# A change to a kernel

A Trainium2 kernel in raw Bass. Each change is traced through the code before it is run; then its result is given, and at the end why.

## The inputs

From the reference program:

~~~python
kernel_name = 'mk_xattn_seq_d4_seqx_r4_9c9aa0'
~~~

The reference program's inputs, by name, type and shape:

~~~text
x: float32 [8, 100, 512]
ctx_2048: float32 [8, 361, 512]
mask_BxS2_ik0: int32 [8, 361]
mask_Bx1xSxS2_ff0: float32 [8, 1, 100, 361]
L0_xattn_q_w: float32 [512, 512]
L0_xattn_q_b: float32 [512]
L0_xattn_kv_w: float32 [512, 1024]
L0_xattn_kv_b: float32 [1024]
L0_xattn_out_w: float32 [512, 512]
L0_xattn_out_b: float32 [512]
L0_xattn_postnorm_w: float32 [512]
L0_xattn_mlp_w1: float32 [512, 2048]
L0_xattn_mlp_b1: float32 [2048]
L0_xattn_mlp_w2: float32 [2048, 512]
L0_xattn_mlp_b2: float32 [512]
L1_xattn_ln1_w: float32 [512]
L1_xattn_ln1_b: float32 [512]
L1_xattn_ln2_w: float32 [512]
L1_xattn_ln2_b: float32 [512]
L1_xattn_maa_x: float32 [512]
L1_xattn_maa_w: float32 [512]
L1_xattn_maa_k: float32 [512]
L1_xattn_maa_v: float32 [512]
L1_xattn_maa_r: float32 [512]
L1_xattn_maa_g: float32 [512]
L1_xattn_maa_w1: float32 [512, 160]
L1_xattn_maa_w2: float32 [5, 32, 512]
L1_xattn_time_decay: float32 [512]
L1_xattn_decay_w1: float32 [512, 64]
L1_xattn_decay_w2: float32 [64, 512]
L1_xattn_faaaa: float32 [32, 16, 1]
L1_xattn_Wr: float32 [512, 512]
L1_xattn_Wk: float32 [512, 512]
L1_xattn_Wv: float32 [512, 512]
L1_xattn_Wg: float32 [512, 512]
L1_xattn_Wo: float32 [512, 512]
L1_xattn_gn_w: float32 [512]
L1_xattn_gn_b: float32 [512]
L1_xattn_fmaa_k: float32 [512]
L1_xattn_fmaa_r: float32 [512]
L1_xattn_fWk: float32 [512, 512]
L1_xattn_fWr: float32 [512, 512]
L1_xattn_fWv: float32 [512, 512]
L2_xattn_ln1_scale: float32 [512]
L2_xattn_ln1_offset: float32 [512]
L2_xattn_wq1: float32 [512, 2048]
L2_xattn_bq1: float32 [2048]
L2_xattn_wk1: float32 [512, 2048]
L2_xattn_bk1: float32 [2048]
L2_xattn_wv1: float32 [512, 2048]
L2_xattn_bv1: float32 [2048]
L2_xattn_wo1: float32 [2048, 512]
L2_xattn_bo1: float32 [512]
L2_xattn_bias_k1: float32 [1, 1, 16, 128]
L2_xattn_bias_v1: float32 [1, 1, 16, 128]
L2_xattn_ln2_scale: float32 [512]
L2_xattn_ln2_offset: float32 [512]
L2_xattn_wq2: float32 [512, 2048]
L2_xattn_bq2: float32 [2048]
L2_xattn_wk2: float32 [512, 2048]
L2_xattn_bk2: float32 [2048]
L2_xattn_wv2: float32 [512, 2048]
L2_xattn_bv2: float32 [2048]
L2_xattn_wo2: float32 [2048, 512]
L2_xattn_bo2: float32 [512]
L2_xattn_bias_k2: float32 [1, 1, 16, 128]
L2_xattn_bias_v2: float32 [1, 1, 16, 128]
L2_xattn_ln_mlp_scale: float32 [512]
L2_xattn_ln_mlp_offset: float32 [512]
L2_xattn_w_fc1: float32 [512, 2048]
L2_xattn_b_fc1: float32 [2048]
L2_xattn_w_fc2: float32 [2048, 512]
L2_xattn_b_fc2: float32 [512]
L3_xattn_Wq: float32 [512, 512]
L3_xattn_bq: float32 [512]
L3_xattn_Wk: float32 [512, 128]
L3_xattn_bk: float32 [128]
L3_xattn_Wv: float32 [512, 128]
L3_xattn_bv: float32 [128]
L3_xattn_Wo: float32 [512, 512]
L3_xattn_bo: float32 [512]
L3_xattn_gamma: float32 [512]
L3_xattn_beta: float32 [512]
~~~

## The kernel

This version passes the check below. Parts that the changes do not touch are left out, as marked.

~~~python
from contextlib import ExitStack
import concourse.bass as bass
from concourse import mybir
F32 = mybir.dt.float32
F32R = mybir.dt.float32r
I32 = mybir.dt.int32
ALU = mybir.AluOpType
ACT = mybir.ActivationFunctionType
AX = mybir.AxisListType
P = 128
B, L, D = 8, 100, 512
S = 361
# ... lines 13 to 145 left out
def layer0_attention(nc, k, ins, ctx, attT):
# ... lines 147 to 150 left out
    RING = 8
    TURN, ATTEND = 3, 4
# ... lines 153 to 171 left out
    BANKS = 2
# ... lines 173 to 175 left out
    with ExitStack() as own:
# ... lines 177 to 183 left out
        mask_add = [sb(f"mask_add{s}", [L, N0]) for s in range(2)]
# ... lines 185 to 193 left out
        probs = [sb(f"probs{i}", [L, N0]) for i in range(RING)]
# ... lines 195 to 198 left out
        work = [own.enter_context(nc.psum_tensor(f"work{i}", [P, 512], F32)) for i in range(BANKS)]
        ps_scores = [own.enter_context(nc.psum_tensor(f"scores{i}", [P, 512], F32)) for i in range(QUAD0)]
# ... lines 201 to 214 left out
        keys_done, keys_copied = sem("l0_keys_done"), sem("l0_keys_copied")
        values_done, values_copied = sem("l0_values_done"), sem("l0_values_copied")
# ... lines 217 to 220 left out
        shifted = sem("l0_shifted")
# ... lines 222 to 228 left out
        def bank(kind, b, j):
            return work[number[kind, b, j] % BANKS]
        def wait_evacuated(eng, kind, b, j):
# ... lines 232 to 235 left out
            elif kind == "k":
                eng.wait_ge(keys_copied, KT * b + j + 1)
            else:
                eng.wait_ge(values_copied, NT0 * b + j + 1)
# ... lines 240 to 279 left out
        def _(pool):
            k.sems.clear_ended(pool)
            pool.memset(hcat[:, 3, :], 0.0).then_inc(padded, 1)
            for h in range(HEADS):
                pool.wait_ge(inverted, h + 1)
                p, column_ = probs[h % RING], h % (2 * H0)
# ... lines 286 to 288 left out
        def _(pe):
# ... lines 290 to 324 left out
            def scores(b, m):
                s, h = b % 2, b * H0 + m * QUAD0
                pe.wait_ge(q_copied, b + 1)
                pe.wait_ge(keys_copied, KT * b + m + 1)
                for i in range(QUAD0):
                    if h + i >= QUAD0:
                        pe.wait_ge(shifted, h + i - QUAD0 + 1)
                    rows = slice(DH0 * i, DH0 * (i + 1))
                    pe.matmul(ps_scores[i][0:L, 0:N0], qT[s][rows, m, :], keysT[s][rows, m, :], start=True, stop=True
                              ).then_inc(scored, 1)
            def turn(h):
# ... lines 336 to 338 left out
                for j in range(NT0):
                    mm = pe.transpose(ps_probsT[0:T0, j * L:(j + 1) * L], probs[h % RING][:, j * T0:(j + 1) * T0],
                                      k.ident[0:L, 0:L])
                mm.then_inc(turned, 1)
            def attend(b, m):
                h = b * H0 + m * QUAD0
                if m == 0:
                    pe.wait_ge(values_copied, NT0 * (b + 1))
# ... lines 347 to 358 left out
            for g in range(HEADS + ATTEND):
# ... lines 360 to 364 left out
                if 0 <= g - TURN < HEADS:
                    turn(g - TURN)
                for u in units[1:]:
                    unit(*u)
                h = g - ATTEND
# ... lines 370 to 372 left out
        def _(act):
            def evacuate(kind, b, j):
# ... lines 375 to 382 left out
                elif kind == "k":
# ... lines 384 to 386 left out
                    act.activation(keysT[s][:, j, :], src[:, 0:N0], ACT.Identity, scale=1.0 / DH0,
                                   bias=keys_bias[:, j:j + 1]).then_inc(keys_copied, 1)
# ... lines 389 to 403 left out
            for g in range(HEADS + ATTEND):
                if g < HEADS:
                    act.wait_ge(shifted, g + 1)
                    column_ = g % (2 * H0)
                    act.activation(probs[g % RING][:], probs[g % RING][:], ACT.Exp, scale=-1.0,
                                   bias=neg_max[:, column_:column_ + 1], accum_out=sums[:, column_:column_ + 1]
                                   ).then_inc(exped, 1)
                h = g - TURN
# ... lines 412 to 416 left out
                h = g - ATTEND
# ... lines 418 to 423 left out
        def _(dve):
            def evacuate(kind, b, j):
# ... lines 426 to 436 left out
                elif kind == "v":
# ... lines 438 to 440 left out
                    dve.tensor_tensor(values[s][:, j, :], src[0:T0, :], v_bias[0:T0, 1:2 * D:2], ALU.add
                                      ).then_inc(values_copied, 1)
            def build_mask(b):
                dve.wait_ge(mask_loaded, 16 * (b + 1))
                if b >= 2:
                    dve.wait_ge(shifted, H0 * (b - 1))
                dve.tensor_scalar(mask_add[b % 2][:, 0:S], mask_i[:], 0, MASKED, ALU.is_equal, ALU.mult
# ... lines 448 to 461 left out
            for s in range(2):
                dve.memset(mask_add[s][:, S:S + L], 0.0)
                last = dve.memset(mask_add[s][:, S + L:N0], MASKED)
# ... lines 465 to 476 left out
            for g in range(HEADS + ATTEND):
                if g < HEADS:
# ... lines 479 to 484 left out
                    dve.tensor_tensor_reduce(probs[g % RING][:], ps_scores[g % QUAD0][0:L, 0:N0], mask_add[b % 2][:],
                                             -1.0, 3e38, ALU.add, ALU.min, neg_max[:, column_:column_ + 1]
                                             ).then_inc(shifted, 1)
                if 1 <= g <= HEADS:
                    invert(g - 1)
                h = g - TURN
# ... lines 491 to 514 left out
        before = self.first[stage] + j - len(self.banks)
# ... lines 516 to 529 left out
def psum_banks(nc, ctx, name, n):
    return [ctx.enter_context(nc.psum_tensor(f"{name}{i}", [P, 512], F32)) for i in range(n)]
# ... lines 532 to 564 left out
def statistics_semaphores(nc, k, ctx):
    k.stat_sem = {n: ctx.enter_context(nc.semaphore(f"norm_{n}")) for n in
                  ("summed", "aggregated", "shifted", "inverted", "normed")}
    k.norms = 0
def norm_half_dve(dve, k, src, dst, stats, eps, half, n):
# ... lines 570 to 581 left out
    dve.tensor_scalar(stats.shifted[:, r], stats.mean_var[:, r, 1], eps, None, ALU.add).then_inc(sem["shifted"], 1)
# ... lines 583 to 587 left out
def invert_half_pool(pool, k, stats, half, n):
    r = slice(4 * half, 4 * half + 4)
    pool.wait_ge(k.stat_sem["shifted"], n + 1)
    pool.tensor_tensor(stats.inverse[:, r], stats.shifted[:, r], k.minus_half[0:L, 0:4], ALU.pow
                       ).then_inc(k.stat_sem["inverted"], 1)
def norm_stats(nc, ctx, name):
    def sb(what, shape):
        return ctx.enter_context(nc.sbuf_tensor(f"{name}_{what}", shape, F32))
# ... lines 596 to 598 left out
    stats.shifted = sb("shifted", [L, B])
    stats.inverse = sb("inverse", [L, B])
    return stats
def norm_features(nc, k, ctx, name, dst, scale, offset, eps, split=None, state=None, add_row=None):
# ... lines 603 to 606 left out
    with ExitStack() as own:
# ... lines 608 to 610 left out
        tiles = Tiles(k, name, psum_banks(nc, own, f"{name}_ps", 8), [("T", 2 * KT, "ad")])
# ... lines 612 to 658 left out
def mlp(nc, k, ctx, name, hT, w1, w2, bias1, func):
# ... lines 660 to 668 left out
    with ExitStack() as own:
# ... lines 670 to 675 left out
        banks = psum_banks(nc, own, f"{name}_ps", UP)
        sums = psum_banks(nc, own, f"{name}_sums", KT)
        ps_token = psum_banks(nc, own, f"{name}_token", 1)
# ... lines 679 to 837 left out
def layer0_output(nc, k, ins, ctx, attT, split):
    with ExitStack() as own:
# ... lines 840 to 851 left out
        tiles = Tiles(k, "l0o", psum_banks(nc, own, "l0o_ps", 8),
# ... lines 853 to 957 left out
def layer1_mixing(nc, k, ins, ctx, xa, T):
    with ExitStack() as own:
# ... lines 960 to 985 left out
        tiles = Tiles(k, "l1m", psum_banks(nc, own, "l1m_ps", 8), stages)
# ... lines 987 to 1255 left out
def layer1_output(nc, k, ins, ctx, T, yT):
    with ExitStack() as own:
# ... lines 1258 to 1267 left out
        tiles = Tiles(k, "l1o", psum_banks(nc, own, "l1o_ps", 8),
# ... lines 1269 to 1319 left out
                tiles.wait_out(pool, "own", [j])
# ... lines 1321 to 1334 left out
                tiles.wait_filled(dve, "own", j)
                dve.tensor_tensor(tile_of(square, j), tiles.bank("own", j)[:, 0:HALF], tile_of(T["v"], j), ALU.mult
                                  ).then_inc(tiles.emptied["d"], 1)
# ... lines 1338 to 1350 left out
def layer1_channel_mix(nc, k, ins, ctx, xc):
    with ExitStack() as own:
# ... lines 1353 to 1365 left out
        tiles = Tiles(k, "l1c", psum_banks(nc, own, "l1c_ps", 8),
# ... lines 1367 to 1471 left out
def layer2_attention(nc, k, ins, ctx, layer, hT):
    w = {n: ins[f"L2_xattn_{n}{layer}"] for n in WEIGHTS2}
    W = G2 * DH2
    with ExitStack() as own:
# ... lines 1476 to 1492 left out
        probs = [sb(f"p{i}", [L, N2]) for i in range(4)]
# ... lines 1494 to 1498 left out
        work = psum_banks(nc, own, f"work2_{layer}_", 3)
        ps_scores = psum_banks(nc, own, f"scores2_{layer}_", 2)
        ps_turned = psum_banks(nc, own, f"turned2_{layer}_", 2)
        ps_o = psum_banks(nc, own, f"o2_{layer}_", 1)[0]
# ... lines 1503 to 1535 left out
        assert TILES2 % len(work) == 0
        def bank(*tile):
            return work[ROUND_TILES.index(tile) % len(work)]
# ... lines 1539 to 1558 left out
        def _(pool):
# ... lines 1560 to 1563 left out
            for i in range(4):
                last = pool.memset(probs[i][:, N2 - 1:N2], 0.0)
# ... lines 1566 to 1580 left out
        def _(pe):
# ... lines 1582 to 1584 left out
            with pe.Fori(0, N_GROUPS) as group:
                with pe.Fori(0, HALVES) as half:
                    r = HALVES * group + half
                    def start_tile(*tile):
                        wait_copied(pe, r, ROUND_TILES.index(tile) - len(work))
# ... lines 1590 to 1592 left out
                    def keys(c, j):
# ... lines 1594 to 1612 left out
                    def scores(x):
# ... lines 1614 to 1620 left out
                        pe.matmul(ps_scores[x % 2][0:L, 0:KEYS2], qT[:, j, c * L:(c + 1) * L], keysT[c % 2][:, j, :],
                                  start=True, stop=True).then_inc(scored, 1)
                    def turn(x):
                        pe.wait_ge(scaled, at(r, UNITS, x))
                        pe.wait_ge(turned_copied, at(r, UNITS, x - 2))
                        for n in range(NT2):
                            mm = pe.transpose(ps_turned[x % 2][0:T2, n * L:(n + 1) * L],
                                              probs[x % 4][:, n * T2:(n + 1) * T2], k.ident[0:L, 0:L])
# ... lines 1629 to 1659 left out
                    for j in range(G2):
                        keys(0, j)
                        if j < NT2:
                            value_tile(0, j)
                    for x in range(UNITS + 1):
# ... lines 1665 to 1667 left out
                        if c + 1 < QUAD:
                            keys(c + 1, j)
# ... lines 1670 to 1679 left out
        def _(act):
# ... lines 1681 to 1687 left out
            with act.Fori(0, N_GROUPS) as group:
# ... lines 1689 to 1697 left out
                with act.Fori(0, HALVES) as half:
# ... lines 1699 to 1711 left out
                    for x in range(UNITS + 1):
                        c, j = unit_of(x)
                        if x < UNITS:
                            act.wait_ge(maxed, at(r, UNITS, x))
                            act.wait_ge(turned, at(r, UNITS, x - 4))
                            act.activation(probs[x % 4][:, 0:KEYS2], ps_scores[x % 2][0:L, 0:KEYS2], ACT.Exp,
# ... lines 1718 to 1727 left out
        def _(dve):
# ... lines 1729 to 1735 left out
            with dve.Fori(0, N_GROUPS) as group:
# ... lines 1737 to 1741 left out
                with dve.Fori(0, HALVES) as half:
# ... lines 1743 to 1762 left out
                    for x in range(UNITS + 1):
                        c, j = unit_of(x)
                        if x < UNITS:
                            dve.wait_ge(scored, at(r, UNITS, x))
                            dve.tensor_reduce(neg_max[:, x:x + 1], ps_scores[x % 2][0:L, 0:KEYS2], AX.X, ALU.max,
# ... lines 1768 to 1771 left out
                            p = probs[x % 4][:, 0:KEYS2]
# ... lines 1773 to 1784 left out
            hT = Split(own, nc, f"l2_hT{layer}", [P, KT, B * L])
            with ExitStack() as inner:
                whole = inner.enter_context(nc.sbuf_tensor(f"l2_whole{layer}", [P, KT, B * L], F32))
                norm_features(nc, k, ctx, f"l2ln{layer}", whole,
                              f"L2_xattn_ln{layer}_scale", f"L2_xattn_ln{layer}_offset", 1e-5, split=hT,
                              add_row=ins[f"L2_xattn_bo{layer}"])
            layer2_attention(nc, k, ins, ctx, layer, hT)
    with ExitStack() as own:
        hT = Split(own, nc, "l2_hTm", [P, KT, B * L])
        with ExitStack() as inner:
            whole = inner.enter_context(nc.sbuf_tensor("l2_whole_m", [P, KT, B * L], F32))
            norm_features(nc, k, ctx, "l2lnm", whole, "L2_xattn_ln_mlp_scale", "L2_xattn_ln_mlp_offset", 1e-5,
                          split=hT, add_row=ins["L2_xattn_b_fc2"])
        mlp(nc, k, ctx, "l2mlp", hT, ins["L2_xattn_w_fc1"], ins["L2_xattn_w_fc2"], "L2_xattn_b_fc1", ACT.Gelu)
H3, KV3, Q3, DH3 = 32, 8, 4, 16
T3, NT3 = 121, 3
N3 = T3 * NT3
def layer3_queries(nc, k, ins, ctx, queries):
    with ExitStack() as own:
        own.callback(k.sems.end_phase)
        Wq = own.enter_context(nc.sbuf_tensor("Wq3", [P, KT, D], F32))
        Wq_grouped = own.enter_context(nc.sbuf_tensor("Wq3_grouped", [P, KT, Q3, P], F32))
        xT = own.enter_context(nc.sbuf_tensor("xT3", [P, KT, B * L], F32))
        whole = own.enter_context(nc.sbuf_tensor("queries_whole", [P, Q3, B * L], F32))
        tiles = Tiles(k, "l3q", psum_banks(nc, own, "l3q_ps", 8),
                      [("xT", 2 * KT, "ad"), ("q", HALVES * Q3, "da")])
        loaded = k.sems.take("l3q_loaded")
        grouped = k.sems.take("l3q_grouped")
        rounded = k.sems.take("l3q_rounded")
        block = own.enter_context(nc.Block())
        @block.sync
        def _(sp):
            load_features(sp, Wq, ins["L3_xattn_Wq"], loaded)
        @block.gpsimd
        def _(pool):
            k.sems.clear_ended(pool)
        @block.tensor
        def _(pe):
            turn_tokens(pe, k, tiles, "xT", k.X, lambda b: None)
            pe.wait_ge(grouped, KT)
            for half in range(HALVES):
                tiles.wait_out(pe, "xT", range(half * KT, (half + 1) * KT))
                for g in range(Q3):
                    j = half * Q3 + g
                    tiles.wait_free(pe, "q", j)
                    for t in range(KT):
                        mm = pe.matmul(tiles.bank("q", j)[:, 0:HALF], Wq_grouped[:, t, g, :], half_tokens(xT, t, half),
                                       start=(t == 0), stop=(t == KT - 1))
                    mm.then_inc(tiles.filled, 1)
        @block.scalar
        def _(act):
            for j in tiles.mine("a", "xT"):
                tiles.wait_filled(act, "xT", j)
                act.activation(half_tokens(xT, j % KT, j // KT), tiles.bank("xT", j)[:, 0:HALF], ACT.Copy
                               ).then_inc(tiles.emptied["a"], 1)
            for j in tiles.mine("a", "q"):
                tiles.wait_filled(act, "q", j)
                act.activation(half_tokens(whole, j % Q3, j // Q3), tiles.bank("q", j)[:, 0:HALF], ACT.Identity,
                               bias=column(k, "L3_xattn_bq", j % Q3)).then_inc(tiles.emptied["a"], 1)
            round_tiles(act, tiles, "q", queries, whole, rounded)
        @block.vector
        def _(dve):
            for j in tiles.mine("d", "xT"):
                tiles.wait_filled(dve, "xT", j)
                dve.tensor_copy(half_tokens(xT, j % KT, j // KT), tiles.bank("xT", j)[:, 0:HALF]
                                ).then_inc(tiles.emptied["d"], 1)
            dve.wait_ge(loaded, 16)
            for t in range(KT):
                dve.tensor_copy(Wq_grouped[:, t].rearrange("p g (v d) -> p g v d", v=KV3),
                                Wq[:, t, :].rearrange("p (v g d) -> p g v d", v=KV3, g=Q3)).then_inc(grouped, 1)
            for j in tiles.mine("d", "q"):
                tiles.wait_filled(dve, "q", j)
                dve.tensor_scalar(half_tokens(whole, j % Q3, j // Q3), tiles.bank("q", j)[:, 0:HALF],
                                  column(k, "L3_xattn_bq", j % Q3), None, ALU.add).then_inc(tiles.emptied["d"], 1)
            split_tiles(dve, queries, whole, rounded)
def layer3_attention(nc, k, ins, ctx, queries, attT):
    BLOCKS = 3
    PAIRS = KV3 // 2
    R = 2 * DH3
    EVEN = N3 + N3 % 2
# ... lines 1865 to 1876 stand in the diff
        e, x = divmod(x, GROUP)
        m, g = divmod(x, Q3)
        return b, e, m, g
    with ExitStack() as own:
        own.callback(k.sems.end_phase)
        def sb(name, shape, dt=F32):
            return own.enter_context(nc.sbuf_tensor(name, shape, dt))
        def sem(name):
            return k.sems.take(name)
        Wk = sb("Wk3", [P, KT, P])
        Wv = sb("Wv3", [P, KT, P])
        v_bias = sb("v_bias3", [P, P])
        head_rows = sb("head_rows", [P, KV3])
        ones = sb("ones3", [T3, 2, R])
        cT = [sb(f"cT3_{s}", [P, KT, N3]) for s in range(2)]
        cT_parts = [sb(f"cT3_{part}", [P, KT, S]) for part in ("hi", "lo")]
        mask_add = [sb(f"mask3_{s}", [L, N3]) for s in range(2)]
        q_heads = [sb(f"q_heads3_{s}", [BLOCKS * R, KV3, Q3, L], F32R) for s in range(2)]
        q_batch = [sb(f"q_batch3_{s}", [P, 2, Q3, L]) for s in range(2)]
        keysT = sb("keysT3", [P, N3])
        keys_hi = sb("keys_hi3", [P, N3], F32R)
        keys = [sb(f"keys3_{s}", [BLOCKS * R, PAIRS, EVEN], F32R) for s in range(2)]
        values = [sb(f"values3_{s}", [T3, NT3, PAIRS, 2, R]) for s in range(2)]
        probs = [sb(f"probs3_{i}", [L, N3]) for i in range(PROBS)]
# ... lines 1901 to 1908 stand in the diff
        padded = sem("padded3")
        rows_ready = sem("head_rows_ready")
        cT_loaded = sem("cT3_loaded")
        cT_summed = sem("cT3_summed")
        mask_loaded = [sem(f"mask3_loaded{s}") for s in range(2)]
        keys_done, values_done = sem("keys_done3"), sem("values_done3")
        keys_copied = sem("keys_copied3")
        keys_rounded = sem("keys_rounded3")
        hi_stacked = sem("hi_stacked3")
        lo_stacked = sem("lo_stacked3")
        values_copied = sem("values_copied3")
        q_loaded = sem("q_loaded3")
        headed = sem("headed3")
        scored = sem("scored3")
        shifted = sem("shifted3")
        exped = sem("exped3")
        turned = sem("turned3")
        copied_act, copied_dve = sem("copied_act3"), sem("copied_dve3")
        attended = sem("attended3")
        inverted = sem("inverted3")
        att_copied = sem("att_copied3")
        def wait_probsT(eng, h):
            eng.wait_ge(copied_act, h // 2 + 1)
            if h:
                eng.wait_ge(copied_dve, (h + 1) // 2)
        def probsT_of(h):
            b, e, m, g = head_of(h)
            return probsT[h // GROUP % 2][m][:, :, g * L:(g + 1) * L]
        block = own.enter_context(nc.Block())
        @block.sync
        def _(sp):
            load_features(sp, Wk, ins["L3_xattn_Wk"], loaded)
            load_features(sp, Wv, ins["L3_xattn_Wv"], loaded)
            sp.dma_start(v_bias[:], ins["L3_xattn_bv"].partition_broadcast(P)).then_inc(loaded, 16)
            sp.wait_ge(padded, 1)
            for b in range(B):
                s = b % 2
                if b >= 2:
                    sp.wait_ge(headed, BLOCKS * PAIRS * (b - 1))
                for n, part in enumerate((queries.hi, queries.lo)):
                    sp.dma_start(q_batch[s][:, n], part[:, :, b * L:(b + 1) * L].bitcast(F32)).then_inc(q_loaded, 16)
                if b:
                    sp.wait_ge(cT_summed, b)
                for dst, part in zip(cT_parts, ("hi", "lo")):
                    sp.dma_start(dst[:], k.ctxT[part][b].bitcast(F32)).then_inc(cT_loaded, 16)
                if b >= 2:
                    sp.wait_ge(shifted, H3 * (b - 1))
                sp.dma_start(mask_add[s][:, 0:S], ins["mask_Bx1xSxS2_ff0"][b, 0]).then_inc(mask_loaded[s], 16)
        @block.gpsimd
        def _(pool):
            k.sems.clear_ended(pool)
            for s in range(2):
                pool.memset(values[s][:], 0.0)
                pool.memset(cT[s][:, :, S:N3], 0.0)
                pool.memset(keys[s][:, :, N3:EVEN].bitcast(F32), 0.0)
                pool.memset(mask_add[s][:, S:N3], MASKED)
            pool.memset(ones[:, 0, 0:DH3], 1.0)
            pool.memset(ones[:, 0, DH3:R], 0.0)
            pool.memset(ones[:, 1, 0:DH3], 0.0)
            pool.memset(ones[:, 1, DH3:R], 1.0).then_inc(padded, 1)
            pool.wait_ge(rows_ready, 1)
            for b in range(B):
                s = b % 2
                pool.wait_ge(cT_loaded, 32 * (b + 1))
                if b >= 2:
                    pool.wait_ge(values_done, b - 1)
                if b:
                    pool.wait_ge(headed, BLOCKS * PAIRS * b)
                pool.tensor_tensor(cT[s][:, :, 0:S], cT_parts[0][:], cT_parts[1][:], ALU.add).then_inc(cT_summed, 1)
                pool.wait_ge(cT_summed, b + 1)
                if b >= 2:
                    pool.wait_ge(scored, H3 * (b - 1))
                pool.wait_ge(q_loaded, 32 * (b + 1))
                for m in range(PAIRS):
                    rows = slice(R * m, R * (m + 1))
                    for block_, part in enumerate((0, 0, 1)):
                        n = BLOCKS * PAIRS * b + BLOCKS * m + block_
                        if n:
                            pool.wait_ge(headed, n)
                        pool.tensor_tensor(
                            q_heads[s][R * block_:R * (block_ + 1), 2 * m:2 * m + 2],
                            q_batch[s][rows, part].unsqueeze(1).broadcast_to([R, 2, Q3, L]),
                            head_rows[rows, 2 * m:2 * m + 2].unsqueeze(2).unsqueeze(3).broadcast_to([R, 2, Q3, L]),
                            ALU.mult).then_inc(headed, 1)
        @block.tensor
        def _(pe):
            pe.wait_ge(loaded, 48)
            def project_keys(b, t):
# ... lines 1997 to 2010 stand in the diff
                if piece == PIECES - 1:
                    mm.then_inc(values_done, 1)
            def scores(h):
                b, e, m, g = head_of(h)
                if g == 0 and e == 0:
# ... lines 2016 to 2024 stand in the diff
                if h >= 2:
                    wait_probsT(pe, h - 2)
                for j in range(NT3):
                    mm = pe.transpose(ps_turned[h % 2][0:T3, j * L:(j + 1) * L],
                                      probs[h % PROBS][:, j * T3:(j + 1) * T3], k.ident[0:L, 0:L])
                mm.then_inc(turned, 1)
            def attend(b, e, piece):
                j, part = divmod(piece, 2)
                group = 2 * b + e
                if piece == 0:
                    wait_probsT(pe, GROUP * group + GROUP - 1)
                    if e == 0:
                        pe.wait_ge(values_copied, b + 1)
                        if b:
                            pe.wait_ge(att_copied, Q3 * b)
                for m in range(PAIRS):
                    if part == 0:
                        pe.matmul(ps_att[R * m:R * (m + 1), 0:Q3 * L], values[b % 2][:, j, m, e, :],
                                  probsT[group % 2][m][:, j, :], start=(e == 0 and j == 0), stop=(e == 1 and j == NT3 - 1))
                    else:
                        mm = pe.matmul(ps_sums[R * m:R * (m + 1), 0:Q3 * L], ones[:, e, :], probsT[group % 2][m][:, j, :],
                                       start=(e == 0 and j == 0), stop=(e == 1 and j == NT3 - 1))
                if piece == PIECES - 1:
                    mm.then_inc(attended, 1)
            for t in range(KT):
                project_keys(0, t)
            for piece in range(PIECES):
                project_values(0, piece)
            for h in range(HEADS + ATTEND[1][-1] + 1 - H3):
                if h < HEADS:
                    scores(h)
                if 0 <= h - TURN < HEADS:
                    turn(h - TURN)
                b, x = divmod(h, H3)
                if b and x + H3 in ATTEND[1]:
                    attend(b - 1, 1, ATTEND[1].index(x + H3))
                if b < B and x in ATTEND[0]:
                    attend(b, 0, ATTEND[0].index(x))
                if b + 1 < B:
                    if 0 <= x - KEYS < KT:
                        project_keys(b + 1, x - KEYS)
                    if x in VALUES:
                        project_values(b + 1, VALUES.index(x))
        @block.scalar
        def _(act):
            def copy_keys(b):
                act.wait_ge(keys_done, b + 1)
                if b:
                    act.wait_ge(lo_stacked, PAIRS * b)
                act.activation(keysT[:], work[0][:, 0:N3], ACT.Identity, bias=column(k, "L3_xattn_bk")
                               ).then_inc(keys_copied, 1)
            def round_keys(b):
                act.wait_ge(keys_copied, b + 1)
                act.activation(keys_hi[:], keysT[:], ACT.Copy).then_inc(keys_rounded, 1)
            def stack_pair(b, m, copy):
                if copy == 0:
                    act.wait_ge(keys_rounded, b + 1)
                rows = slice(2 * R * copy, 2 * R * copy + R)
                act.activation(keys[b % 2][rows, m, 0:N3], keysT[R * m:R * (m + 1), :], ACT.Copy).then_inc(hi_stacked, 1)
            copy_keys(0)
            round_keys(0)
            for m in range(PAIRS):
                for copy in range(2):
                    stack_pair(0, m, copy)
            for h in range(HEADS + TURN):
                if h < HEADS:
                    act.wait_ge(shifted, h + 1)
                    act.activation(probs[h % PROBS][:], probs[h % PROBS][:], ACT.Exp, bias=neg_max[:, h % H3:h % H3 + 1],
                                   scale=-1.0).then_inc(exped, 1)
                x = h - TURN
                if x >= 0 and x % 2 == 0:
                    act.wait_ge(turned, x + 1)
                    if x >= 2 * GROUP:
                        act.wait_ge(attended, x // GROUP - 1)
                    act.activation(probsT_of(x), ps_turned[x % 2][0:T3, 0:NT3 * L].rearrange("p (j l) -> p j l", j=NT3),
                                   ACT.Copy).then_inc(copied_act, 1)
                b, x = divmod(h, H3)
                if b + 1 < B:
                    if x == KEYS_COPY:
                        copy_keys(b + 1)
                    if x == KEYS_COPY + 1:
                        round_keys(b + 1)
                    if x in STACK:
                        stack_pair(b + 1, *divmod(STACK.index(x), 2))
        @block.vector
        def _(dve):
            dve.tensor_scalar(head_rows[:], k.head_of[:], DH3 ** -0.5, None, ALU.mult).then_inc(rows_ready, 1)
            dve.wait_ge(loaded, 48)
            dve.wait_ge(padded, 1)
            def copy_values(b, e):
                if e == 0:
                    dve.wait_ge(values_done, b + 1)
                    if b >= 2:
                        dve.wait_ge(attended, 2 * (b - 1))
                src = work[1][0:T3, 0:NT3 * P].rearrange("p (j m e d) -> p j m e d", j=NT3, m=PAIRS, e=2)
                bias = v_bias[0:T3, :].rearrange("p (m e d) -> p m e d", m=PAIRS, e=2)
                for j in range(NT3):
                    last = dve.tensor_tensor(values[b % 2][:, j, :, e, e * DH3:(e + 1) * DH3], src[:, j, :, e, :],
                                             bias[:, :, e, :], ALU.add)
                if e == 1:
                    last.then_inc(values_copied, 1)
            def stack_pair(b, m):
                dve.wait_ge(keys_rounded, b + 1)
                rows = slice(R * m, R * (m + 1))
                dve.tensor_tensor(keys[b % 2][R:2 * R, m, 0:N3], keysT[rows, :], keys_hi[rows, :].bitcast(F32), ALU.subtract
                                  ).then_inc(lo_stacked, 1)
            def copy_attended(b, g):
                if g == 0:
                    dve.wait_ge(attended, 2 * (b + 1))
                columns = slice(g * L, (g + 1) * L)
                dve.reciprocal(inverse[:, columns], ps_sums[:, columns]).then_inc(inverted, 1)
                dve.wait_ge(inverted, Q3 * b + g + 1)
                dve.tensor_tensor(attT[:, g, b * L:(b + 1) * L], ps_att[:, columns], inverse[:, columns], ALU.mult
                                  ).then_inc(att_copied, 1)
            for e in range(2):
                copy_values(0, e)
            for m in range(PAIRS):
                stack_pair(0, m)
            for h in range(HEADS + DIVIDE + 2 * Q3):
                b, x = divmod(h, H3)
                if h < HEADS:
                    if x == 0:
                        dve.wait_ge(mask_loaded[b % 2], 16 * (b // 2 + 1))
# ... lines 2148 to 2154 stand in the diff
                    dve.wait_ge(turned, y + 1)
                    if y >= 2 * GROUP:
                        dve.wait_ge(attended, y // GROUP - 1)
                    dve.tensor_copy(probsT_of(y), ps_turned[y % 2][0:T3, 0:NT3 * L].rearrange("p (j l) -> p j l", j=NT3)
                                    ).then_inc(copied_dve, 1)
                if b and x - DIVIDE in range(0, 2 * Q3, 2):
                    copy_attended(b - 1, (x - DIVIDE) // 2)
                if b + 1 < B:
                    if x - KEYS_COPY - 5 in range(0, 2 * PAIRS, 2):
                        stack_pair(b + 1, (x - KEYS_COPY - 5) // 2)
                    if x in (VALUES[-1] + 1, VALUES[-1] + 3):
                        copy_values(b + 1, (x - VALUES[-1]) // 2)
def layer3_output(nc, k, ins, ctx, attT, out):
    with ExitStack() as own:
        own.callback(k.sems.end_phase)
        def sb(name, shape):
            return own.enter_context(nc.sbuf_tensor(name, shape, F32))
        def sem(name):
            return k.sems.take(name)
        Wo = sb("Wo3", [P, KT, D])
        rows = {n: sb(f"{n}_row3", [L, D]) for n in ("bo", "gamma", "beta")}
        Y = sb("Y3", [L, B, D])
        stats = norm_stats(nc, own, "l3n")
        n0 = k.norms
        k.norms += HALVES
        tiles = Tiles(k, "l3o", psum_banks(nc, own, "l3o_ps", 8), [("out", B, "d")])
        loaded = sem("l3o_loaded")
        LOADS = 2 * Q3 + len(rows)
        residual = sem("l3o_residual")
        scaled = sem("l3o_scaled")
        offset = sem("l3o_offset")
        stored = sem("l3o_stored")
        block = own.enter_context(nc.Block())
        @block.sync
        def _(sp):
            rows_of = ins["L3_xattn_Wo"].rearrange("(m e g d) n -> m e d g n", m=KT, e=2, g=Q3)
            for m in range(KT):
                for e in range(2):
                    first = (2 * m + e) * DH3
                    sp.dma_start(Wo[first:first + DH3, :, :], rows_of[m, e]).then_inc(loaded, 16)
            for n, row in rows.items():
                sp.dma_start(row[:], ins[f"L3_xattn_{n}"].partition_broadcast(L)).then_inc(loaded, 16)
            for b in range(B):
                sp.wait_ge(offset, b + 1)
                sp.dma_start(out[b], Y[:, b, :]).then_inc(stored, 16)
            sp.wait_ge(stored, 16 * B)
        @block.tensor
        def _(pe):
            pe.wait_ge(loaded, LOADS * 16)
            project_tokens(pe, tiles, "out", attT, Wo, KT)
        @block.gpsimd
        def _(pool):
            k.sems.clear_ended(pool)
            pool.wait_ge(loaded, LOADS * 16)
            for b in range(B):
                pool.tensor_tensor(Y[:, b, :], k.X[:, b, :], rows["bo"][:], ALU.add).then_inc(residual, 1)
            for half in range(HALVES):
                invert_half_pool(pool, k, stats, half, n0 + half)
                for c in range(4):
                    b = 4 * half + c
                    pool.wait_ge(scaled, b + 1)
                    pool.tensor_tensor(Y[:, b, :], Y[:, b, :], rows["beta"][:], ALU.add).then_inc(offset, 1)
        @block.vector
        def _(dve):
            for half in range(HALVES):
                for c in range(4):
                    b = 4 * half + c
                    tiles.wait_filled(dve, "out", b)
                    dve.wait_ge(residual, b + 1)
                    dve.tensor_tensor(Y[:, b, :], Y[:, b, :], tiles.bank("out", b)[0:L, :], ALU.add
                                      ).then_inc(tiles.emptied["d"], 1)
                tiles.wait_out(dve, "out", [4 * half + 3])
                norm_half_dve(dve, k, Y, Y, stats, 1e-6, half, n0 + half)
                for c in range(4):
                    b = 4 * half + c
                    dve.wait_ge(k.stat_sem["normed"], 4 * n0 + b + 1)
                    dve.tensor_tensor(Y[:, b, :], Y[:, b, :], rows["gamma"][:], ALU.mult).then_inc(scaled, 1)
def layer3(nc, k, ins, ctx, out):
    with ExitStack() as own:
        attT = own.enter_context(nc.sbuf_tensor("attT3", [P, KT, B * L], F32))
# ... lines 2235 to 2271 left out
~~~

## The check

Each version is built for the chip and then run in the instruction-level simulator with its race detector on. The run must end, and the outputs must be finite and agree with the reference within bounds. A version can fail by a data race, a semaphore race, a deadlock, NaN or inf, wrong values, a read of memory that it has not written, or a refusal by the build. The simulator fills memory that was never written with NaN and refuses most reads of bytes that still belong to an earlier tile. The race detector takes semaphore waits and drains, with what follows from them, as order. Queue order serves between TensorE's matmuls and transposes, except in the row-tile case below; on another engine it does not order a compute instruction's write after an earlier compute instruction's read, whatever the distance. It also counts as data races, when nothing orders them, two engines on one PSUM bank and 32-partition quadrant, reads included; two matmuls from different row tiles of one tiling mode into one bank and quadrant; and two Pool instructions in which different Q7 cores both read or both write the same 16 partitions, the cores being counted from each operand's start partition. A wait on an engine's compute instruction covers its earlier compute instructions. Most reads of SBUF or PSUM bytes last written under another tensor's name are refused, padding included.

## Change 1, to the kernel above

~~~diff
--- before.py
+++ after.py
@@ -1865,12 +1865,13 @@
     PROBS = 8
     GROUP = PAIRS * Q3
     HEADS = B * H3
-    TURN = 3
+    TURN = 4
+    SCORES = 3
     PIECES = 2 * NT3
-    ATTEND = ([GROUP + 5 + 2 * i for i in range(PIECES)], [2 * GROUP + 4 + i for i in range(PIECES)])
-    KEYS, VALUES = 10, (14, 16, 18, 22, 24, 26)
+    ATTEND = ([22, 23, 25, 27, 29, 31], [2 * GROUP + 5 + i for i in range(PIECES)])
+    KEYS, VALUES = 10, (17, 18, 19, 20, 24, 26)
     KEYS_COPY = KEYS + KT + 1
-    DIVIDE = 11
+    DIVIDE = 12
     STACK = [KEYS_COPY + 2 + i for i in range(0, 14, 2)] + [H3 - 1]
     def head_of(h):
         b, x = divmod(h, H3)
@@ -1901,8 +1902,8 @@
         probsT = [[sb(f"probsT3_{i}_{m}", [T3, NT3, Q3 * L]) for m in range(PAIRS)] for i in range(2)]
         neg_max = sb("neg_max3", [L, H3])
         inverse = sb("inverse3", [P, Q3 * L])
-        work = psum_banks(nc, own, "work3_", 2)
-        ps_scores = psum_banks(nc, own, "scores3_", 2)
+        work = psum_banks(nc, own, "work3_", 1) * 2
+        ps_scores = psum_banks(nc, own, "scores3_", SCORES)
         ps_turned = psum_banks(nc, own, "turned3_", 2)
         ps_att, ps_sums = psum_banks(nc, own, "att3_", 2)
         loaded = sem("loaded3")
@@ -1997,14 +1998,14 @@
                 if t == 0:
                     pe.wait_ge(cT_summed, b + 1)
                     if b:
-                        pe.wait_ge(keys_copied, b)
+                        pe.wait_ge(values_copied, b)
                 mm = pe.matmul(work[0][:, 0:N3], Wk[:, t, :], cT[b % 2][:, t, :], start=(t == 0), stop=(t == KT - 1))
                 if t == KT - 1:
                     mm.then_inc(keys_done, 1)
             def project_values(b, piece):
                 j, half = divmod(piece, 2)
-                if piece == 0 and b:
-                    pe.wait_ge(values_copied, b)
+                if piece == 0:
+                    pe.wait_ge(keys_copied, b + 1)
                 for t in range(KT // 2 * half, KT // 2 * (half + 1)):
                     mm = pe.matmul(work[1][0:T3, j * P:(j + 1) * P], cT[b % 2][:, t, j * T3:(j + 1) * T3], Wv[:, t, :],
                                    start=(t == 0), stop=(t == KT - 1))
@@ -2016,9 +2017,9 @@
                     pe.wait_ge(hi_stacked, 2 * (PAIRS * b + m + 1))
                     pe.wait_ge(lo_stacked, PAIRS * b + m + 1)
                     pe.wait_ge(headed, BLOCKS * (PAIRS * b + m + 1))
-                if h >= 2:
-                    pe.wait_ge(shifted, h - 1)
-                pe.matmul(ps_scores[h % 2][0:L, 0:EVEN], q_heads[b % 2][:, 2 * m + e, g, :], keys[b % 2][:, m, :],
+                if h >= SCORES:
+                    pe.wait_ge(shifted, h - SCORES + 1)
+                pe.matmul(ps_scores[h % SCORES][0:L, 0:EVEN], q_heads[b % 2][:, 2 * m + e, g, :], keys[b % 2][:, m, :],
                           start=True, stop=True).then_inc(scored, 1)
             def turn(h):
                 pe.wait_ge(exped, h + 1)
@@ -2148,7 +2149,7 @@
                     dve.wait_ge(scored, h + 1)
                     if h >= PROBS:
                         dve.wait_ge(turned, h - PROBS + 1)
-                    dve.tensor_tensor_reduce(probs[h % PROBS][:], ps_scores[h % 2][0:L, 0:N3], mask_add[b % 2][:],
+                    dve.tensor_tensor_reduce(probs[h % PROBS][:], ps_scores[h % SCORES][0:L, 0:N3], mask_add[b % 2][:],
                                              -1.0, 3e38, ALU.add, ALU.min, neg_max[:, x:x + 1]).then_inc(shifted, 1)
                 y = h - TURN
                 if 0 <= y < HEADS and y % 2 == 1:
~~~

### Trace

1. Hunks in order.
 - Constants: `TURN` 3→4, `SCORES = 3` added, `ATTEND` becomes [22,23,25,27,29,31] and [37..42], `VALUES` becomes (17,18,19,20,24,26), and `DIVIDE` 11→12.
 - Banks: `work` becomes one bank listed twice, and `ps_scores` grows from two banks to three.
 - `project_keys`: its wait moves from `keys_copied` to `values_copied`.
 - `project_values`: piece 0 now waits on `keys_copied >= b + 1`.
 - `scores`: waits `shifted >= h - SCORES + 1` and writes bank h % 3.
 - `tensor_tensor_reduce`: reads bank h % 3.

2. Space and legality. PSUM holds 1 work + 3 scores + 2 turned + 2 att = 8 banks, the same total as before. The Trainium skill gives 8 banks of 2 KiB per partition, so this fits exactly. The widest work use is `NT3 * P` = 384 fp32 and the widest score use is `EVEN` = 364, both under 512. `psum_banks(...) * 2` repeats one tensor object, so keys and values go by a single name and a read never crosses names. SBUF does not change.

3. Does sharing the work bank order keys against values?
 - Prologue: `project_keys(0, 0..3)` ends with `keys_done` = 1. ACT's `copy_keys(0)` waits for 1, reads the bank and makes `keys_copied` = 1. `project_values(0, 0)` waits `keys_copied >= 1`, so PE writes only after that read. DVE's `copy_values(0, e)` waits `values_done >= 1`.
 - Batch b at x = 10: `project_keys(b+1, 0)` waits `values_copied >= b+1`. That is incremented by the last add of `copy_values(b, 1)`, and a wait on it covers the engine's earlier ones, including both e halves.
 - The dropped `keys_copied` wait follows from the chain: `project_values(b)` already waited `keys_copied >= b+1` earlier on PE. ACT, DVE and PE never meet unordered in the bank.

4. Do the accumulation groups in the shared bank disturb each other? Keys of b+1 are issued at x = 10, 11, 12, 13 and close with `stop` at t = 3. Values begin at x = 17. Pieces run j0 half 0, j0 half 1, j1, and so on, each j starting at t = 0 and finishing before the next. Per the Trainium skill, a first matmul clears written-bits for the whole bank but leaves data alone, so finished columns of j0 survive the start of j1. No group is open when another starts. All use 128 contraction rows, so no two row tiles meet there. The 121 × 384 block read by DVE is entirely rewritten by the value matmuls.

5. Can the new wait at x = 17 block for ever? `keys_copied >= b+2` comes from ACT at x = `KEYS_COPY` = 15. ACT there needs `shifted >= 32b+16`, hence PE's scores up to x = 15. It also needs `keys_done >= b+2`, from PE at x = 13, and `lo_stacked >= 4(b+1)`, from the previous batch's DVE trips 20, 22, 24 and 26. For b = 0 the stacks come from the prologue. All of these precede PE trip 17.

6. The value copy. `VALUES[-1]` = 26, so DVE copies at x = 27 and 29, with e = 1//2 = 0 and 3//2 = 1. `values_done >= b+2` is set at PE trip 26. `attended >= 2b` is set at PE x = 10, where `attend(b-1, 1)` ends. PE trips up to 26 need DVE only up to about trip 24. No cycle arises.

7. The three score banks. Head 3 writes bank 0 after `shifted >= 1`; head 100 writes bank 1 after `shifted >= 98`, which covers head 97, that bank's last reader; head 255 waits 253, covering head 252. DVE reads `ps_scores[h % SCORES]` after `scored >= h+1`. Both sides use the same modulus.

8. `TURN` = 4 and the ring of 8. At PE trip h, `turn(h-4)` needs `exped >= h-3` from ACT trip h-4. It also needs head h-6 copied, which happens on ACT or DVE trip h-2. That trip needs `scored` for h-2 and `turned` for h-6, both issued on PE trip h-2. At DVE trip h, writing `probs[h % 8]` waits `turned >= h-7`, from PE trip h-4. Its copy of y = h-4 waits for PE trip h, after `scores(h)`. Parity is kept: even heads go to ACT and `ps_turned[0]`, odd to DVE and `ps_turned[1]`. The ACT loop ends at h = 259, copying head 254 at 258; DVE copies 255 at 259.

9. Is `probsT` complete before attend? Group 2b ends with head 32b+15, copied on DVE trip 19; `attend(b, 0)` starts at 22 behind `wait_probsT(32b+15)`. Group 2b+1 ends with head 32b+31, copied on trip 35; its attend starts at 37. For reuse, head 32b+32 is copied at trip 36 behind `attended >= 2b+1`, reached at x = 31. Head 32b+16, at trip 20, waits `attended >= 2b`, reached at x = 10. Each lies in PE's past by then, so neither overwrite nor deadlock follows.

10. Output accumulators. `copy_attended(b-1, g)` runs at x = 12, 14, 16, 18 behind `attended >= 2b`. The next `start` in `ps_att` and `ps_sums`, at x = 22, waits `att_copied >= 4b`, which covers the four divides and the earlier reciprocals. The overwrite of `inverse` in the next batch is ordered too: DVE's `attended` wait follows a PE wait on `att_copied`.

11. Loop ends. PE runs range(267): h = 266 is b = 8, x = 10, and x+32 = 42 is the last piece. DVE runs range(276): the last divide is x = 18 at h = 274. Both lists still have six entries, for `PIECES` = 6.

12. Untouched neighbours that use altered indices. ACT's rewrite of `keysT` at x = 15 follows `shifted >= 32b+16`; `scores` at x = 12 had waited the last `hi_stacked`, and `lo_stacked` is waited directly. `neg_max` column reuse is covered by `turned >= h-7`, which follows the exp.

13. Weighing. No step leaves a fault. The riskiest new access is the value matmul into the bank ACT reads for keys; `pe.wait_ge(keys_copied, b + 1)` closes it, with `pe.wait_ge(values_copied, b)` closing the other direction. The forecast is a pass.

Verdict before the run: it passes the check (chance of passing: 92 in 100).

### Result

The version passed the check. It also gave the right result on a Trainium2 chip.

## Why change 1 passed

A near version deadlocked:

~~~text
DeadlockException: Deadlock detected!
simulate(): machine quiescent with 9 timeline(s) still parked — deadlock:
  Core 0: PE waits for ACT, ACT waits for PE.
  The program has branches, so an instruction said to be still to come may never run.
  Core 0: PE is stuck at I-15776 (EventSemaphore, just before kernel.py:2029): copied_act3 (Sem184) is 16 and must be >= 17. ACT I-18245 (Activation, kernel.py:2100) would add 1, but ACT is stuck at it; 111 more instructions would add to it.
[cut]
~~~

From that version to this one:

~~~diff
--- before.py
+++ after.py
@@ -1869,5 +1869,5 @@
     SCORES = 3
     PIECES = 2 * NT3
-    ATTEND = ([GROUP + 6 + 2 * i for i in range(PIECES)], [2 * GROUP + 5 + i for i in range(PIECES)])
+    ATTEND = ([22, 23, 25, 27, 29, 31], [2 * GROUP + 5 + i for i in range(PIECES)])
     KEYS, VALUES = 10, (17, 18, 19, 20, 24, 26)
     KEYS_COPY = KEYS + KT + 1
~~~

The easiest place to break it was the last entry of `ATTEND[0]`. `attend` increments `attended` only at `piece == PIECES - 1`, and piece 5 of group e = 0 is issued only when `x in ATTEND[0]`, with `b, x = divmod(h, H3)`. Since x runs from 0 to 31, the entry must not exceed 31. The new list ends at 31, so every piece is issued.

The near version's `GROUP + 6 + 2 * i` gives 22, 24, 26, 28, 30, 32. No trip has x = 32, so piece 5 and its increment never happen. Its run fits this exactly. ACT copies heads 0, 2, ..., 30, which makes `copied_act3` 16. At head 32, `act.wait_ge(attended, x // GROUP - 1)` asks for 1 and stays parked. On trip 38 PE's `turn(34)` calls `wait_probsT(pe, 32)`, which needs `copied_act` >= 17. The next chance to raise `attended` is piece 5 of `attend(0, 1)` on trip 42, behind PE's own wait. The counts agree: 128 even heads less 16 leaves the stuck copy and 111 more.

The deciding rule, an entry below `H3`, comes from the code; the message confirms the stall. The old list, `GROUP + 5 + 2 * i`, ended at 31 as well.

The trace in hindsight. The forecast was right. Step 9 decided it: it places `attended` >= 2b+1 "reached at x = 31" and pairs it with the copy of head 32b+32 at trip 36, the very wait that parks in the near version. Step 11 adds that both lists have six entries, though it does not spell out that each entry of the first must lie below 32; the values in step 1 show it. Step 10 has one slip: the `start` in `ps_sums` belongs to piece 1, at x = 23, not 22; it comes after the same `att_copied` wait on PE, so its conclusion stands. Apart from the value of `KT`, none rests on left-out lines. The pass settles the doubts over the shared work bank and the `TURN` of 4 for the simulator, and the right result on the chip agrees with it. Step 13 names the shared bank as riskiest, while the near version fell to the schedule list.

To carry over. When a schedule list is matched against a loop remainder such as `x in ATTEND[0]`, check that every entry, above all the one carrying the semaphore increment, lies inside the remainder's range.
